# A change to a kernel

A Trainium2 kernel in raw Bass. Each change is traced through the code before it is run; then its result is given, and at the end why.

## The inputs

The reference program's inputs, by name, type and shape:

~~~text
L0_attn_x: float32 [32, 256, 128]
L0_attn_Wkqv: float32 [16, 128, 264]
L0_attn_bkqv: float32 [16, 264]
L0_attn_Wp: float32 [128, 128]
L0_attn_bp: float32 [128]
L0_ffn_gate_w: float32 [16, 128]
L0_ffn_e_bias: float32 [16]
L0_ffn_gate_proj: float32 [16, 64, 128]
L0_ffn_up_proj: float32 [16, 64, 128]
L0_ffn_down_proj: float32 [16, 128, 64]
L0_ffn_shared_gate_w: float32 [64, 128]
L0_ffn_shared_up_w: float32 [64, 128]
L0_ffn_shared_down_w: float32 [128, 64]
L1_attn_wq: float32 [128, 128]
L1_attn_wk: float32 [128, 128]
L1_attn_wv: float32 [128, 128]
L1_attn_wo: float32 [128, 128]
L1_ffn_w1: float32 [128, 512]
L1_ffn_b1: float32 [512]
L1_ffn_w2: float32 [512, 128]
L1_ffn_b2: float32 [128]
~~~

## The kernel

This version passes the check below. Parts that the changes do not touch are left out, as marked.

~~~python
from contextlib import ExitStack
import concourse.bass as bass
from concourse import mybir
ALU = mybir.AluOpType
ACT = mybir.ActivationFunctionType
F32 = mybir.dt.float32
BF16 = mybir.dt.bfloat16
F32R = mybir.dt.float32r
AX_X = mybir.AxisListType.X
P = 128
H = 16
DH = P // H
N = 256
TB = N // P
VW = DH + 1
LN_EPS = 1e-5
E = 16
INTER = 64
NG = 4
EG = E // NG
TOP_K = 4
TOPK_GROUP = 2
SCALING = 2.5
PAIRS = E // 2
BLOCKS = PAIRS + 1
CHUNK = 512
TC = CHUNK // P
WIDTH = 512
WB = WIDTH // P
PARTS = 3
BIG = 1e15
TINY = 1e-15
DEN_MIN = 1e-6
C_IDENT, C_MASK, C_ZSUM, C_LAST, C_SEL, C_WIDTH = 0, P, 2 * P, 3 * P, 4 * P, 4 * P + PAIRS * P
R_BP, R_EB, R_B2, R_WIDTH = 0, P, P + E, 2 * P + E
ROWS = 32
def after(engine, semaphore, count):
    if isinstance(count, int) and count <= 0:
        return
    engine.wait_ge(semaphore, count)
def pe_split_product(nc, out, hi, lo, other_hi, other_lo, stop):
    nc.tensor.matmul(out, hi, other_hi, start=True, stop=False)
    nc.tensor.matmul(out, hi, other_lo, start=False, stop=False)
    return nc.tensor.matmul(out, lo, other_hi, start=False, stop=stop)
class Names:
    def __init__(self, nc, stack):
        self.nc, self.stack = nc, stack
    def sb(self, name, shape, dt=F32):
        return self.stack.enter_context(self.nc.sbuf_tensor(name, shape, dt))
    def ps(self, name, shape, dt=F32):
        return self.stack.enter_context(self.nc.psum_tensor(name, shape, dt))
    def sem(self, name):
        return self.stack.enter_context(self.nc.semaphore(name))
def load_and_fold(nc, io, keep, tiles):
    with ExitStack() as stack:
        m = Names(nc, stack)
        consts = m.sb("consts_sb", [P, C_WIDTH])
# ... lines 58 to 90 left out
        for rows, pair in ((gate_rows, keep.gateT), (up_rows, keep.upT)):
# ... lines 92 to 94 left out
        down = down_cols[:, 0:E, :].rearrange("p (j e) i -> p j (e i)", e=2)
# ... lines 96 to 108 left out
        with nc.Block() as block:
            @block.sync
            def _(sp):
                sp.dma_start(keep.ident, io["consts"][:, C_IDENT:C_IDENT + P]).then_inc(consts_in, 16)
                sp.dma_start(consts[:, :], io["consts"]).then_inc(consts_in, 16)
# ... lines 114 to 145 left out
            def _(pool):
                nc.gpsimd.memset(ones_row[:, :], 1.0).then_inc(ones_set, 1)
                for part in keep.gateT + keep.upT:
                    nc.gpsimd.memset(part[:, PAIRS, INTER:P].bitcast(F32), 0.0).then_inc(ones_set, 1)
                nc.gpsimd.memset(keep.downT[:, PAIRS, :], 0.0).then_inc(ones_set, 1)
            @block.tensor
            def _(pe):
# ... lines 153 to 155 left out
                for n, (parts, cols, items, dst) in enumerate(jobs):
# ... lines 157 to 161 left out
                    for at, (c, lhsT, rhs) in enumerate(items):
                        if rhs is None:
                            rows = lhsT.shape[0]
                            last = nc.tensor.transpose(bank[i][0:parts, c], lhsT, keep.ident[0:rows, 0:rows])
                        else:
                            more = at > 0 and items[at - 1][0] == c
                            last = nc.tensor.matmul(bank[i][0:parts, c], lhsT, rhs, start=not more,
                                                    stop=at + 1 == len(items) or items[at + 1][0] != c)
                    last.then_inc(bank_full[i], 1)
            @block.vector
            def _(dve):
# ... lines 173 to 179 stand in the diff
                    dve.wait_ge(bank_full[i], count_at[i][n])
                    src = bank[i][0:parts, 0:cols]
                    scale = float(P) ** -0.5
                    if isinstance(dst, tuple):
                        hi, lo = dst
                        src = src.rearrange("p (a b) -> p a b", a=hi.shape[1])
                        scale = scale if n >= folds_from else 1.0
                        split += 1
                        dve.wait_ge(rounded, split)
                        ins = nc.vector.scalar_tensor_tensor(out=lo, in0=src, scalar=scale, in1=hi, op0=ALU.mult,
                                                             op1=ALU.subtract)
                    else:
# ... lines 192 to 195 left out
                        ins = nc.vector.tensor_copy(dst, src)
                    ins.then_inc(bank_read[i], 1)
# ... lines 198 to 202 left out
            def _(act):
# ... lines 204 to 212 left out
def rstd_of_all(nc, keep, tiles, name):
    with ExitStack() as stack:
        m = Names(nc, stack)
        std, eps = m.sb(f"std_{name}", [P, tiles]), m.sb(f"eps_{name}", [P, 1])
        eps_set, var_done, std_done = m.sem(f"eps_set_{name}"), m.sem(f"var_done_{name}"), m.sem(f"std_done_{name}")
        inverted = m.sem(f"inverted_{name}")
        with nc.Block() as block:
            @block.scalar
            def _(act):
                act.wait_ge(eps_set, 1)
                act.wait_ge(var_done, tiles)
                nc.scalar.activation(std[:, :], keep.mv[:, :, 1], ACT.Sqrt, bias=eps[:, 0:1]).then_inc(std_done, 1)
            @block.vector
            def _(dve):
                nc.vector.memset(eps[:, :], LN_EPS).then_inc(eps_set, 1)
                for t in range(tiles):
                    nc.vector.bn_aggr(keep.mv[:, t, :], keep.stats[:, t, :]).then_inc(var_done, 1)
                dve.wait_ge(std_done, 1)
                nc.vector.reciprocal(keep.rstd[:, :], std[:, :]).then_inc(inverted, 1)
                dve.wait_ge(inverted, 1)
                nc.vector.scalar_tensor_tensor(out=keep.shift[:, :], in0=keep.mv[:, :, 0], scalar=-1.0,
                                               in1=keep.rstd[:, :], op0=ALU.mult, op1=ALU.mult)
def causal_attention(nc, keep, batches):
    pairs = batches // 2
    PT = 2 * TB
# ... lines 238 to 246 left out
    with ExitStack() as stack:
        m = Names(nc, stack)
        xh = m.sb("xh0", [P, PT, P])
        xTs = m.sb("xTs0", [P, W2])
        ones = m.sb("ones0", [P, 4])
        x_hi = m.sb("x_hi", [P, 2, W2], F32R)
        x_lo = m.sb("x_lo", [P, 2, W2], F32R)
# ... lines 254 to 268 left out
        misc = m.ps("misc0", [P, 512])
        set_up, cleared = m.sem("set_up"), m.sem("cleared")
        xh_done, xh_turned, xTs_done = m.sem("xh_done"), m.sem("xh_turned"), m.sem("xTs_done")
        x_rounded, x_split, bp_added = m.sem("x_rounded"), m.sem("x_split"), m.sem("bp_added")
        v_ready, v_done = m.sem("v_ready"), m.sem("v_done")
        g_ready, g_taken, g_rounded, g_split = m.sem("g_ready"), m.sem("g_taken"), m.sem("g_rounded"), m.sem("g_split")
# ... lines 275 to 277 left out
        attn_turned, attnT_done, proj_ready, res_done = m.sem("attn_turned"), m.sem("attnT_done"), m.sem("proj_ready"), m.sem("res_done")
# ... lines 279 to 289 left out
        def pe_turn_x(pe, p):
            pe.wait_ge(xh_done, (p + 1) * PT)
            after(pe, res_done, p - 1)
            for t in range(PT):
                last = nc.tensor.transpose(misc[:, t * P:(t + 1) * P], xh[:, t, :], keep.ident)
            last.then_inc(xh_turned, 1)
# ... lines 296 to 369 left out
        def act_xT(act, p):
            act.wait_ge(xh_turned, p + 1)
            after(act, v_ready, p)
            after(act, x_split, p)
            nc.scalar.copy(xTs[:, :], misc[:, :]).then_inc(xTs_done, 1)
# ... lines 375 to 455 left out
        def dve_residual(dve, p):
            dve.wait_ge(proj_ready, p + 1)
            dve.wait_ge(bp_added, p + 1)
            xs = keep.x[:, bass.ds(p * PT, PT), :]
            nc.vector.tensor_tensor(xs, misc[:, :].rearrange("p (t d) -> p t d", t=PT), xs, ALU.add
                                    ).then_inc(res_done, 1)
        def dve_stats(dve, p):
            dve.wait_ge(res_done, p + 1)
            for t in range(PT):
                nc.vector.bn_stats(keep.stats[:, p * PT + t, :], keep.x[:, p * PT + t, :])
# ... lines 466 to 477 left out
        with nc.Block() as block:
            @block.tensor
            def _(pe):
# ... lines 481 to 518 left out
            def _(act):
# ... lines 520 to 539 left out
            def _(pool):
                nc.gpsimd.memset(xh[:, :, P - 1:P], 1.0).then_inc(set_up, 1)
# ... lines 542 to 561 left out
            def _(dve):
                dve_norm(dve, 0)
                def body(p, i, first, last):
                    for s in range(SLOTS):
# ... lines 566 to 572 left out
                        if not first:
# ... lines 574 to 577 left out
                            if s == PROJECT_AT + 1:
                                dve_stats(dve, p - 1)
# ... lines 580 to 583 left out
                    dve_turned(dve, END, s)
                dve_copy_o(dve, END, GROUPS - 1)
                for t in range(PT):
                    dve_normalise(dve, END, t)
                dve_residual(dve, END)
                dve_stats(dve, END)
def over_pairs(engine, pairs, body):
    body(0, True)
    if pairs > 1:
        body(1, False)
# ... lines 594 to 738 stand in the diff
        gated = m.sb("gated", [P, 2, CHUNK])
        inter = m.sb("inter", [P, 2, CHUNK])
# ... lines 741 to 790 stand in the diff
                                             x_hi[:, i, :], x_lo[:, i, :], True).then_inc(u_ready, 1)
# ... lines 792 to 864 stand in the diff
                                                        ALU.mult).then_inc(gated_done, 1)
                                dve.wait_ge(gated_done, c * PAIRS + j + 1)
                                dve.wait_ge(w_ready, c * PAIRS + j + 1)
                                nc.vector.tensor_tensor(inter[:, q, :], w_ps[q][:, :], gated[:, q, :],
                                                        ALU.mult).then_inc(inter_done, 1)
# ... lines 870 to 883 stand in the diff
    HP = H // 2
    PITCH = 64
    DROWS = 3 * DH + 4
    IROW, IROWS = 32, 6
    NORM_Q, NORM_K = 3 * DH, 3 * DH + 2
    W2 = 2 * N
    SPARE = 6
    RING = 12
    TURN = 3
    PRODUCTS = (0, 1, 2, 3)
# ... lines 894 to 897 left out
    with ExitStack() as stack:
        m = Names(nc, stack)
        xh = m.sb("xh3", [P, TB, P])
        xTs = m.sb("xTs3", [P, N])
# ... lines 902 to 918 left out
        misc = m.ps("misc3", [P, 512])
# ... lines 920 to 924 left out
        S_ = m.sem
        zeroed, v_cleared = S_("zeroed"), S_("v_cleared")
        xh_done, xh_turned, xT_done, qkv_ready = S_("xh_done3"), S_("xh_turned3"), S_("xT_done3"), S_("qkv_ready")
# ... lines 928 to 935 left out
        attn_turned, attnT_done, proj_ready, res_done = S_("attn_turned3"), S_("attnT_done3"), S_("proj_ready3"), S_("res_done3")
# ... lines 937 to 944 left out
        def pe_turn_x(pe, b):
            pe.wait_ge(xh_done, (b + 1) * TB)
            after(pe, res_done, b - 3)
            after(pe, hi_done, b * TB)
            after(pe, qkv_taken, b * TB)
            for j in range(TB):
                last = nc.tensor.transpose(misc[:, j * P:(j + 1) * P], xh[:, j, :], keep.ident)
            last.then_inc(xh_turned, 1)
        def pe_qkv(pe, b, j):
            pe.wait_ge(xT_done, b + 1)
# ... lines 955 to 958 left out
        def pe_turn_rows(pe, b, p):
# ... lines 960 to 962 left out
            for side in range(2):
                for j in range(TB):
                    at = (side * TB + j) * P
# ... lines 966 to 968 left out
        def pe_pairs(pe, b, p, i):
# ... lines 970 to 972 left out
            for j in range(TB):
                for ps, r0, n in ((d_ps, 0, DROWS), (i_ps, IROW, IROWS)):
                    for e in range(2):
                        at = slice(e * PITCH + r0, e * PITCH + r0 + n)
# ... lines 977 to 981 left out
        def pe_values(pe, b, g, i):
# ... lines 983 to 987 left out
            for j in range(TB):
                for q in range(GROUP):
                    out = o_ps[q * ROWS:(q + 1) * ROWS, (g % 2) * N:(g % 2 + 1) * N]
                    at = q % 2 * W2 + j * N
# ... lines 992 to 1014 left out
        def act_norm(act, b):
            after(act, xh_turned, b)
            for j in range(TB):
                t = b * TB + j
                nc.scalar.activation(xh[:, j, :], keep.x[:, t, :], ACT.Identity, bias=keep.shift_col(t),
                                     scale=keep.rstd_col(t)).then_inc(xh_done, 1)
        def act_xT(act, b):
            act.wait_ge(xh_turned, b + 1)
            after(act, qkv_ready, b * TB)
            nc.scalar.copy(xTs[:, :], misc[:, 0:N]).then_inc(xT_done, 1)
# ... lines 1025 to 1151 left out
        def dve_residual(dve, b):
            dve.wait_ge(proj_ready, b + 1)
            xs = keep.x[:, bass.ds(b * TB, TB), :]
            nc.vector.tensor_tensor(xs, misc[:, N:2 * N].rearrange("p (t d) -> p t d", t=TB), xs, ALU.add
                                    ).then_inc(res_done, 1)
        def dve_stats(dve, b):
            dve.wait_ge(res_done, b + 1)
            for j in range(TB):
                nc.vector.bn_stats(keep.stats[:, b * TB + j, :], keep.x[:, b * TB + j, :])
# ... lines 1161 to 1270 left out
                def body(b, i, one_before, two_before, three_before, one_after, two_after):
                    for p in PRODUCTS:
                        pool_product(pool, b, p, i)
                    for p in range(HP):
                        pool_sum(pool, b, p, i)
# ... lines 1276 to 1324 left out
def mlp(nc, io, keep, y_dram, tiles):
    pairs = tiles // (2 * TC)
    chunks = 2 * pairs
    with ExitStack() as stack:
        m = Names(nc, stack)
        xh = m.sb("xh4", [P, 2, TC, P])
        xTs = m.sb("xTs4", [P, 2, CHUNK])
# ... lines 1332 to 1335 left out
        x_ps = m.ps("x_ps4", [P, 512])
        h_ps = [m.ps(f"h_ps{i}", [P, 512]) for i in range(4)]
        y_ps = [m.ps(f"y_ps4{i}", [P, 512]) for i in range(2)]
        xh_done, xh_turned, xT_done = m.sem("xh_done4"), m.sem("xh_turned4"), m.sem("xT_done4")
# ... lines 1340 to 1343 left out
        with nc.Block() as block:
            @block.tensor
            def _(pe):
                def turn(c, i):
# ... lines 1348 to 1351 left out
                    last.then_inc(xh_turned, 1)
                def up(c, i, first):
                    pe.wait_ge(xT_done, c + 1)
# ... lines 1355 to 1359 left out
                def down(c, i):
# ... lines 1361 to 1369 left out
                def body(p, first):
                    for i in range(2):
                        c = 2 * p + i
                        turn(c, i)
                        if not (first and i == 0):
                            down(c - 1, 1 - i)
                        up(c, i, first)
# ... lines 1377 to 1379 left out
            def _(act):
                def body(p, first):
                    for i in range(2):
                        c = 2 * p + i
                        act.wait_ge(xh_turned, c + 1)
                        if not first:
                            act.wait_ge(h_ready, (c - 1) * WB)
                        nc.scalar.copy(xTs[:, i, :], x_ps[:, :]).then_inc(xT_done, 1)
                        for w in range(WB):
# ... lines 1389 to 1391 left out
                            nc.scalar.activation(hidden[:, i, w, :], h_ps[w][:, :], ACT.Relu,
                                                 bias=keep.b1T[:, w:w + 1]).then_inc(relu_done, 1)
                over_pairs(act, pairs, body)
            @block.vector
            def _(dve):
                b2 = keep.biases[:, R_B2:R_B2 + P].unsqueeze(1).to_broadcast([P, TC, P])
                def norm(c, i):
                    after(dve, xh_turned, c - 1)
                    for t in range(TC):
                        n = c * TC + t
                        nc.vector.tensor_scalar(xh[:, i, t, :], keep.x[:, n, :], keep.mv[:, n, 0:1],
                                                keep.rstd_col(n), ALU.subtract, ALU.mult).then_inc(xh_done, 1)
                def finish(p, i, first):
# ... lines 1405 to 1407 left out
                    nc.vector.tensor_tensor(y[:, i, :, :], keep.x[:, bass.ds(c * TC, TC), :], b2,
                                            ALU.add).then_inc(bias_added, 1)
                    dve.wait_ge(bias_added, c + 1)
                    dve.wait_ge(y_ready, c + 1)
                    nc.vector.tensor_tensor(y[:, i, :, :], y_ps[i][:, :].rearrange("p (t d) -> p t d", t=TC),
                                            y[:, i, :, :], ALU.add).then_inc(y_done, 1)
                def body(p, first):
                    norm(2 * p, 0)
                    if not first:
                        finish(p - 1, 1, False)
                    norm(2 * p + 1, 1)
                    finish(p, 0, first)
# ... lines 1420 to 1422 left out
            def _(sp):
# ... lines 1424 to 1426 left out
                def body(p, first):
                    for i in range(2):
                        c = 2 * p + i
                        sp.wait_ge(y_done, c + 1)
                        sp.dma_start(dram[:, bass.ds(c * TC, TC), :], y[:, i, :, :]).then_inc(stored[i], 16)
                over_pairs(sp, pairs, body)
                for i in range(2):
                    sp.wait_ge(stored[i], 16 * pairs)
class Kept:
    def __init__(self, m, tiles):
        self.x = m.sb("x", [P, tiles, P])
        self.mv = m.sb("mv", [P, tiles, 2])
        self.rstd = m.sb("rstd", [P, tiles])
        self.shift = m.sb("shift", [P, tiles])
        self.stats = m.sb("stats", [P, tiles, 6])
        self.ident_f = m.sb("ident", [P, P])
        self.ident = self.ident_f[:, :]
        self.ident_bf = m.sb("ident_bf", [P, P], BF16)
        self.biases = m.sb("biases", [P, R_WIDTH])
        self.qkvoT = m.sb("qkvoT", [P, 4, P])
# ... lines 1447 to 1453 stand in the diff
        self.wp = m.sb("wp", [P, P])
        self.gateT = tuple(m.sb(f"gateT_{part}", [P, BLOCKS, P], F32R) for part in ("hi", "lo"))
        self.upT = tuple(m.sb(f"upT_{part}", [P, BLOCKS, P], F32R) for part in ("hi", "lo"))
        self.downT = m.sb("downT", [P, BLOCKS, P])
        self.routerT = m.sb("routerT", [P, E])
    def shift_col(self, t):
# ... lines 1460 to 1469 stand in the diff
        keep = Kept(Names(nc, stack), tiles)
        with ExitStack() as first:
            keep.first_block(Names(nc, first))
            load_and_fold(nc, io, keep, tiles)
            rstd_of_all(nc, keep, tiles, "attn")
# ... lines 1475 to 1484 stand in the diff
        if stop >= 4:
            rstd_of_all(nc, keep, tiles, "mlp")
            mlp(nc, io, keep, out, tiles)
            return
        stored = stack.enter_context(nc.semaphore("stored"))
        with nc.Block() as block:
            @block.sync
            def _(sp):
                y = out.rearrange("b (j p) d -> p (b j) d", p=P)
                sp.dma_start(y, keep.x[:, :, :]).then_inc(stored, 16)
                sp.wait_ge(stored, 16)
def constants():
    import numpy as np
    c = np.zeros((P, C_WIDTH), np.float32)
# ... lines 1499 to 1504 left out
    for part in range(PARTS):
# ... lines 1506 to 1528 left out
~~~

## The check

Each version is built for the chip and then run in the instruction-level simulator with its race detector on. The run must end, and the outputs must be finite and agree with the reference within bounds. A version can fail by a data race, a semaphore race, a deadlock, NaN or inf, wrong values, a read of memory that it has not written, or a refusal by the build. The simulator fills memory that was never written with NaN and refuses most reads of bytes that still belong to an earlier tile.

## Change 1, to the kernel above

~~~diff
--- before.py
+++ after.py
@@ -173,7 +173,7 @@
                 dve.wait_ge(consts_in, 32)
                 nc.vector.tensor_copy(keep.ident_bf[:, :], keep.ident)
                 nc.vector.tensor_copy(keep.mask_bf[:, :], consts[:, C_MASK:C_MASK + P])
-                nc.vector.tensor_copy(keep.sel_bf[:, :], consts[0:PARTS * E, C_SEL:C_WIDTH])
+                nc.vector.tensor_copy(keep.sel[:, :], consts[0:2 * E, C_SEL:C_WIDTH])
                 split = 0
                 for n, (parts, cols, items, dst) in enumerate(jobs):
                     i = n % 4
@@ -594,145 +594,41 @@
     if pairs > 2:
         with engine.Fori(2, pairs) as p:
             body(p, False)
-def route(nc, keep, wide, tiles):
+def over_pairs_ahead(engine, pairs, body):
+    body(0, True, pairs > 1)
+    if pairs > 2:
+        with engine.Fori(1, pairs - 1) as p:
+            body(p, False, True)
+    if pairs > 1:
+        body(pairs - 1, False, False)
+def moe(nc, keep, tiles):
     pairs = tiles // (2 * TC)
+    chunks = 2 * pairs
+    T2 = 2 * TC
+    PARTS_OF_ROUTE = 11
+    TAKEN = (0, 4, 16, 23, 29, 35, 41, 47, 53, 59, 62, 68)
+    STEPS = TAKEN[-1]
+    TURN_AT, LOGITS_AT, WEIGHTS_AT = (1, 3), (2, 4), 6
+    SCORE_AT, SPLIT_AT, ROUTE_AT = 5, (2, 14), 6
     with ExitStack() as stack:
         m = Names(nc, stack)
         xh = m.sb("xh1", [P, 2, TC, P])
         xTs = m.sb("xTs1", [P, 2, CHUNK])
-        logits = m.sb("logits", [P, tiles, E])
-        score = m.sb("score", [P, tiles, E])
-        choice = m.sb("choice", [P, tiles, E])
-        rank = m.sb("rank", [P, tiles, E])
-        test = m.sb("test", [P, tiles, E])
-        hi2 = m.sb("hi2", [P, tiles, NG, 2])
-        sum2 = m.sb("sum2", [P, tiles, NG, 2])
-        gscore = m.sb("gscore", [P, tiles, NG])
-        grank = m.sb("grank", [P, tiles, NG])
-        gtest = m.sb("gtest", [P, tiles, NG])
-        total = m.sb("total", [P, tiles])
-        inv = m.sb("inv", [P, tiles])
-        x_ps = [m.ps(f"x_ps{i}", [P, 512]) for i in range(2)]
-        l_ps = [m.ps(f"l_ps{i}", [P, 512]) for i in range(2)]
-        xh_done, xh_turned = m.sem("xh_done1"), m.sem("xh_turned1")
-        xTs_done, xT_done = m.sem("xTs_done1"), m.sem("xT_done1")
-        l_ready, l_copied = m.sem("l_ready"), m.sem("l_copied")
-        scored, step = m.sem("scored"), m.sem("route_step")
-        with nc.Block() as block:
-            @block.tensor
-            def _(pe):
-                def body(p, first):
-                    for i in range(2):
-                        c = 2 * p + i
-                        pe.wait_ge(xh_done, (c + 1) * TC)
-                        if not first:
-                            pe.wait_ge(xTs_done, c - 1)
-                            pe.wait_ge(xT_done, c - 1)
-                        for t in range(TC):
-                            last = nc.tensor.transpose(x_ps[i][:, t * P:(t + 1) * P], xh[:, i, t, :], keep.ident)
-                        last.then_inc(xh_turned, 1)
-                        pe.wait_ge(xTs_done, c + 1)
-                        if not first:
-                            pe.wait_ge(l_copied, c - 1)
-                        for t in range(TC):
-                            last = nc.tensor.matmul(l_ps[i][:, t * E:(t + 1) * E], xTs[:, i, t * P:(t + 1) * P],
-                                                    keep.routerT[:, :], start=True, stop=True)
-                        last.then_inc(l_ready, 1)
-                over_pairs(pe, pairs, body)
-            @block.scalar
-            def _(act):
-                def body(p, first):
-                    for i in range(2):
-                        c = 2 * p + i
-                        act.wait_ge(xh_turned, c + 1)
-                        if not first:
-                            act.wait_ge(l_ready, c - 1)
-                        nc.scalar.copy(xTs[:, i, :], x_ps[i][:, :]).then_inc(xTs_done, 1)
-                        act.wait_ge(xTs_done, c + 1)
-                        nc.scalar.copy(wide.xT[:, c, :], xTs[:, i, :]).then_inc(xT_done, 1)
-                over_pairs(act, pairs, body)
-                act.wait_ge(l_copied, 2 * pairs)
-                nc.scalar.activation(score[:, :, :], logits[:, :, :], ACT.Sigmoid).then_inc(scored, 1)
-            @block.vector
-            def _(dve):
-                def norm(c, i):
-                    for t in range(TC):
-                        n = c * TC + t
-                        nc.vector.tensor_scalar(xh[:, i, t, :], keep.x[:, n, :], keep.mv[:, n, 0:1],
-                                                keep.rstd_col(n), ALU.subtract, ALU.mult).then_inc(xh_done, 1)
-                def body(p, first):
-                    for i in range(2):
-                        c = 2 * p + i
-                        if not first:
-                            dve.wait_ge(xh_turned, c - 1)
-                        norm(c, i)
-                    for i in range(2):
-                        c = 2 * p + i
-                        dve.wait_ge(l_ready, c + 1)
-                        nc.vector.tensor_copy(logits[:, bass.ds(c * TC, TC), :],
-                                              l_ps[i][:, 0:TC * E].rearrange("p (t e) -> p t e", t=TC)
-                                              ).then_inc(l_copied, 1)
-                over_pairs(dve, pairs, body)
-                steps = [0]
-                def then(ins):
-                    steps[0] += 1
-                    ins.then_inc(step, 1)
-                    dve.wait_ge(step, steps[0])
-                v = nc.vector
-                dve.wait_ge(scored, 1)
-                bias = keep.biases[:, R_EB:R_EB + E].unsqueeze(1).to_broadcast([P, tiles, E])
-                then(v.tensor_tensor(choice[:, :, :], score[:, :, :], bias, ALU.add))
-                quad = choice[:, :, :].rearrange("p t (g h a) -> p t g h a", g=NG, h=2)
-                flat = lambda ap: ap.rearrange("p t g h -> p (t g h)")
-                half = choice[:, :, :].rearrange("p t (q a) -> p (t q) a", a=2)
-                hi2f, sum2f = flat(hi2[:, :, :, :]), flat(sum2[:, :, :, :])
-                v.tensor_tensor(hi2f, half[:, :, 0], half[:, :, 1], ALU.max)
-                then(v.tensor_tensor(sum2f, half[:, :, 0], half[:, :, 1], ALU.add))
-                hi2p = hi2[:, :, :, :].rearrange("p t g h -> p (t g) h")
-                sum2p = sum2[:, :, :, :].rearrange("p t g h -> p (t g) h")
-                gs = gscore[:, :, :].rearrange("p t g -> p (t g)")
-                gt = gtest[:, :, :].rearrange("p t g -> p (t g)")
-                v.tensor_tensor(gs, hi2p[:, :, 0], hi2p[:, :, 1], ALU.add)
-                then(v.tensor_tensor(gt, sum2p[:, :, 0], sum2p[:, :, 1], ALU.max))
-                then(v.tensor_tensor(gs, gs, gt, ALU.max))
-                def ranks(values, rank, test, width):
-                    for e in range(width):
-                        ins = v.memset(rank[:, :, e:e + 1], float(width - 1 - e))
-                    then(ins)
-                    for d in range(1, width):
-                        lo, hi = slice(0, width - d), slice(d, width)
-                        then(v.tensor_tensor(test[:, :, lo], values[:, :, lo], values[:, :, hi], ALU.is_ge))
-                        then(v.tensor_tensor(rank[:, :, lo], rank[:, :, lo], test[:, :, lo], ALU.subtract))
-                        then(v.tensor_tensor(rank[:, :, hi], rank[:, :, hi], test[:, :, lo], ALU.add))
-                ranks(gscore, grank, gtest, NG)
-                then(v.tensor_scalar(gtest[:, :, :], grank[:, :, :], float(TOPK_GROUP), None, ALU.is_lt))
-                grouped = choice[:, :, :].rearrange("p t (g a) -> p (t g) a", g=NG)
-                then(v.tensor_tensor(grouped, grouped,
-                                     gtest[:, :, :].rearrange("p t g -> p (t g)").unsqueeze(2)
-                                     .to_broadcast([P, tiles * NG, EG]), ALU.mult))
-                ranks(choice, rank, test, E)
-                then(v.scalar_tensor_tensor(out=test[:, :, :], in0=rank[:, :, :], scalar=float(TOP_K),
-                                            in1=score[:, :, :], op0=ALU.is_lt, op1=ALU.mult))
-                then(v.tensor_reduce(total[:, :], test[:, :, :], AX_X, ALU.add))
-                then(v.tensor_scalar(total[:, :], total[:, :], 1e-20, None, ALU.add))
-                then(v.reciprocal(inv[:, :], total[:, :]))
-                then(v.scalar_tensor_tensor(out=rank[:, :, :], in0=test[:, :, :], scalar=SCALING,
-                                            in1=inv[:, :].unsqueeze(2).to_broadcast([P, tiles, E]),
-                                            op0=ALU.mult, op1=ALU.mult))
-                v.memset(wide.weight[:, tiles:tiles + TC, :], 0.0)
-                v.memset(wide.xT[:, tiles // TC, :], 0.0)
-                for part in range(PARTS):
-                    w = wide.weight[:, 0:tiles, part * E:(part + 1) * E]
-                    then(v.tensor_copy(w, rank[:, :, :]))
-                    if part < PARTS - 1:
-                        then(v.tensor_tensor(rank[:, :, :], rank[:, :, :], w, ALU.subtract))
-def experts(nc, keep, wide, tiles):
-    pairs = tiles // (2 * TC)
-    chunks = 2 * pairs
-    with ExitStack() as stack:
-        m = Names(nc, stack)
-        wst = m.sb("wst", [P, 2, TC, PARTS * E], BF16)
-        wT = m.sb("wT", [PARTS * E, 2, CHUNK], BF16)
+        logits = m.sb("logits", [P, T2, E])
+        score = m.sb("score", [P, T2, E])
+        choice = m.sb("choice", [P, T2, E])
+        rank = m.sb("rank", [P, T2, E])
+        test = m.sb("test", [P, T2, E])
+        hi2 = m.sb("hi2", [P, T2, NG, 2])
+        sum2 = m.sb("sum2", [P, T2, NG, 2])
+        gscore = m.sb("gscore", [P, T2, NG])
+        grank = m.sb("grank", [P, T2, NG])
+        gtest = m.sb("gtest", [P, T2, NG])
+        total = m.sb("total", [P, T2])
+        inv = m.sb("inv", [P, T2])
+        level = m.sb("level", [P, E])
+        wst = m.sb("wst", [P, T2, 2 * E], F32R)
+        wT = m.sb("wT", [2 * E, 2, CHUNK], F32R)
         x_hi = m.sb("x_hi2", [P, 2, CHUNK], F32R)
         x_lo = m.sb("x_lo2", [P, 2, CHUNK], F32R)
         act_g = m.sb("act_g", [P, 2, CHUNK])
@@ -741,50 +637,156 @@
         g_ps = [m.ps(f"eg_ps{i}", [P, 512]) for i in range(2)]
         u_ps = [m.ps(f"eu_ps{i}", [P, 512]) for i in range(2)]
         w_ps = [m.ps(f"ew_ps{i}", [P, 512]) for i in range(2)]
-        wT_ps = m.ps("wT_ps", [P, 1024], BF16)
+        misc = m.ps("misc1", [P, 512])
         y_ps = m.ps("y_ps", [P, 512])
+        xh_done, xh_turned, xTs_done = m.sem("xh_done1"), m.sem("xh_turned1"), m.sem("xTs_done1")
+        l_ready, l_copied, scored = m.sem("l_ready"), m.sem("l_copied"), m.sem("scored")
+        levels_set, step, wst_done = m.sem("levels_set"), m.sem("route_step"), m.sem("wst_done")
+        w_turned, wT_done = m.sem("w_turned"), m.sem("wT_done")
         x_rounded, x_split = m.sem("x_rounded2"), m.sem("x_split")
-        wst_done, w_turned, wT_done = m.sem("wst_done"), m.sem("w_turned"), m.sem("wT_done")
         g_ready, u_ready, w_ready = m.sem("eg_ready"), m.sem("eu_ready"), m.sem("ew_ready")
         silu_done, gated_done, inter_done = m.sem("silu_done"), m.sem("gated_done"), m.sem("inter_done")
         down_done, res_done = m.sem("down_done"), m.sem("res_done2")
+        def pe_turn_x(pe, c, i):
+            pe.wait_ge(xh_done, (c + 1) * TC)
+            if i == 0:
+                after(pe, wT_done, c - 1)
+            else:
+                pe.wait_ge(l_copied, c)
+            for t in range(TC):
+                last = nc.tensor.transpose(misc[:, t * P:(t + 1) * P], xh[:, i, t, :], keep.ident)
+            last.then_inc(xh_turned, 1)
+        def pe_logits(pe, c, i):
+            pe.wait_ge(xTs_done, c + 1)
+            for t in range(TC):
+                last = nc.tensor.matmul(misc[:, t * E:(t + 1) * E], xTs[:, i, t * P:(t + 1) * P], keep.routerT[:, :],
+                                        start=True, stop=True)
+            last.then_inc(l_ready, 1)
+        def pe_turn_weights(pe, c, i, routed):
+            pe.wait_ge(wst_done, routed)
+            after(pe, wT_done, c)
+            pe.wait_ge(l_copied, 2 * routed)
+            for t in range(TC):
+                last = nc.tensor.transpose(misc[0:2 * E, t * P:(t + 1) * P], wst[:, i * TC + t, :].bitcast(F32), keep.ident)
+            last.then_inc(w_turned, 1)
+        def pe_down(pe, n, j, q, c, first):
+            pe.wait_ge(inter_done, n + 1)
+            if j == 0 and not first:
+                pe.wait_ge(res_done, c)
+            for t in range(TC):
+                last = nc.tensor.matmul(y_ps[:, t * P:(t + 1) * P], inter[:, q, t * P:(t + 1) * P],
+                                        keep.downT[:, j, :], start=(j == 0 and t == 0),
+                                        stop=(j == BLOCKS - 1), skip_group_check=True)
+            last.then_inc(down_done, 1)
+        def act_norm(act, c, i):
+            after(act, xh_turned, c - 1)
+            for t in range(TC):
+                n = c * TC + t
+                nc.scalar.activation(xh[:, i, t, :], keep.x[:, n, :], ACT.Identity, bias=keep.shift_col(n),
+                                     scale=keep.rstd_col(n)).then_inc(xh_done, 1)
+        def act_xT(act, c, i):
+            act.wait_ge(xh_turned, c + 1)
+            after(act, x_split, c - 1)
+            after(act, l_ready, c - 1)
+            nc.scalar.copy(xTs[:, i, :], misc[:, :]).then_inc(xTs_done, 1)
+        def act_logits(act, c, i):
+            act.wait_ge(l_ready, c + 1)
+            nc.scalar.copy(logits[:, i * TC:(i + 1) * TC, :], misc[:, 0:TC * E].rearrange("p (t e) -> p t e", t=TC)
+                           ).then_inc(l_copied, 1)
+        def act_score(act, r):
+            act.wait_ge(l_copied, 2 * r + 2)
+            after(act, wst_done, r)
+            nc.scalar.activation(score[:, :, :], logits[:, :, :], ACT.Sigmoid).then_inc(scored, 1)
+        def act_wT(act, c, i):
+            act.wait_ge(w_turned, c + 1)
+            after(act, w_ready, (c - 1) * PAIRS)
+            nc.scalar.copy(wT[:, i, :], misc[0:2 * E, :]).then_inc(wT_done, 1)
+        def dve_route(dve, r, part):
+            taken = [r * STEPS + TAKEN[part]]
+            def then(ins):
+                taken[0] += 1
+                ins.then_inc(step, 1)
+                dve.wait_ge(step, taken[0])
+            v = nc.vector
+            def ranks(values, rank, test, width, distances):
+                if distances[0] == 1:
+                    first = level[:, E - width:E].unsqueeze(1).to_broadcast([P, T2, width])
+                    then(v.tensor_copy(rank[:, :, :], first))
+                for d in distances:
+                    lo, hi = slice(0, width - d), slice(d, width)
+                    then(v.tensor_tensor(test[:, :, lo], values[:, :, lo], values[:, :, hi], ALU.is_ge))
+                    then(v.tensor_tensor(rank[:, :, lo], rank[:, :, lo], test[:, :, lo], ALU.subtract))
+                    then(v.tensor_tensor(rank[:, :, hi], rank[:, :, hi], test[:, :, lo], ALU.add))
+            gs = gscore[:, :, :].rearrange("p t g -> p (t g)")
+            gt = gtest[:, :, :].rearrange("p t g -> p (t g)")
+            if part == 0:
+                dve.wait_ge(scored, r + 1)
+                bias = keep.biases[:, R_EB:R_EB + E].unsqueeze(1).to_broadcast([P, T2, E])
+                then(v.tensor_tensor(choice[:, :, :], score[:, :, :], bias, ALU.add))
+                half = choice[:, :, :].rearrange("p t (q a) -> p (t q) a", a=2)
+                hi2f = hi2[:, :, :, :].rearrange("p t g h -> p (t g h)")
+                sum2f = sum2[:, :, :, :].rearrange("p t g h -> p (t g h)")
+                v.tensor_tensor(hi2f, half[:, :, 0], half[:, :, 1], ALU.max)
+                then(v.tensor_tensor(sum2f, half[:, :, 0], half[:, :, 1], ALU.add))
+                hi2p = hi2[:, :, :, :].rearrange("p t g h -> p (t g) h")
+                sum2p = sum2[:, :, :, :].rearrange("p t g h -> p (t g) h")
+                v.tensor_tensor(gs, hi2p[:, :, 0], hi2p[:, :, 1], ALU.add)
+                then(v.tensor_tensor(gt, sum2p[:, :, 0], sum2p[:, :, 1], ALU.max))
+                then(v.tensor_tensor(gs, gs, gt, ALU.max))
+            elif part == 1:
+                ranks(gscore, grank, gtest, NG, range(1, NG))
+                then(v.tensor_scalar(gtest[:, :, :], grank[:, :, :], float(TOPK_GROUP), None, ALU.is_lt))
+                grouped = choice[:, :, :].rearrange("p t (g a) -> p (t g) a", g=NG)
+                then(v.tensor_tensor(grouped, grouped, gt.unsqueeze(2).to_broadcast([P, T2 * NG, EG]), ALU.mult))
+            elif part < PARTS_OF_ROUTE - 1:
+                ranks(choice, rank, test, E, range(2 * part - 3, min(2 * part - 1, E)))
+            else:
+                then(v.scalar_tensor_tensor(out=test[:, :, :], in0=rank[:, :, :], scalar=float(TOP_K),
+                                            in1=score[:, :, :], op0=ALU.is_lt, op1=ALU.mult))
+                then(v.tensor_reduce(total[:, :], test[:, :, :], AX_X, ALU.add))
+                then(v.tensor_scalar(total[:, :], total[:, :], 1e-20, None, ALU.add))
+                then(v.reciprocal(inv[:, :], total[:, :]))
+                then(v.scalar_tensor_tensor(out=rank[:, :, :], in0=test[:, :, :], scalar=SCALING,
+                                            in1=inv[:, :].unsqueeze(2).to_broadcast([P, T2, E]),
+                                            op0=ALU.mult, op1=ALU.mult))
+                after(dve, w_turned, 2 * r)
+                then(v.tensor_copy(wst[:, :, 0:E], rank[:, :, :]))
+                v.tensor_tensor(wst[:, :, E:2 * E], rank[:, :, :], wst[:, :, 0:E], ALU.subtract).then_inc(wst_done, 1)
+            assert taken[0] == r * STEPS + TAKEN[part + 1] if isinstance(r, int) else True
+        def dve_split_x(dve, c, i):
+            dve.wait_ge(xTs_done, c + 1)
+            after(dve, u_ready, (c - 1) * BLOCKS)
+            nc.vector.tensor_copy(x_hi[:, i, :], xTs[:, i, :]).then_inc(x_rounded, 1)
+            dve.wait_ge(x_rounded, c + 1)
+            nc.vector.tensor_tensor(x_lo[:, i, :], xTs[:, i, :], x_hi[:, i, :], ALU.subtract).then_inc(x_split, 1)
+        def dve_residual(dve, c):
+            dve.wait_ge(down_done, (c + 1) * BLOCKS)
+            xs = keep.x[:, bass.ds(c * TC, TC), :]
+            nc.vector.tensor_tensor(xs, y_ps[:, :].rearrange("p (t d) -> p t d", t=TC), xs, ALU.add).then_inc(res_done, 1)
+        def dve_stats(c):
+            for t in range(TC):
+                nc.vector.bn_stats(keep.stats[:, c * TC + t, :], keep.x[:, c * TC + t, :])
         with nc.Block() as block:
             @block.tensor
             def _(pe):
-                def weights_staged(c):
-                    pe.wait_ge(wst_done, c + 1)
-                    after(pe, wT_done, c)
-                def turn_weights(i):
-                    for t in range(TC):
-                        last = nc.tensor.transpose(wT_ps[0:PARTS * E, t * P:(t + 1) * P], wst[:, i, t, :],
-                                                   keep.ident_bf[:, :])
-                    last.then_inc(w_turned, 1)
-                def down(n, j, q, c, first):
-                    pe.wait_ge(inter_done, n + 1)
-                    if j == 0 and not first:
-                        pe.wait_ge(res_done, c)
-                    for t in range(TC):
-                        last = nc.tensor.matmul(y_ps[:, t * P:(t + 1) * P], inter[:, q, t * P:(t + 1) * P],
-                                                keep.downT[:, j, :], start=(j == 0 and t == 0),
-                                                stop=(j == BLOCKS - 1), skip_group_check=True)
-                    last.then_inc(down_done, 1)
-                def body(p, first):
+                for c in range(2):
+                    pe_turn_x(pe, c, c)
+                    pe_logits(pe, c, c)
+                pe_turn_weights(pe, 0, 0, 1)
+                def body(p, first, ahead):
                     for i in range(2):
                         c = 2 * p + i
                         for j in range(BLOCKS):
-                            q = (i * BLOCKS + j) % 2
+                            at = i * BLOCKS + j
+                            q = at % 2
                             n = c * BLOCKS + j
                             early = first and i == 0
-                            if j == 6:
-                                weights_staged(c + 1)
                             if not (early and j < 2):
                                 pe.wait_ge(silu_done, n - 1)
                             if j == 0:
                                 pe.wait_ge(x_split, c + 1)
                             pe_split_product(nc, g_ps[q][:, :], keep.gateT[0][:, j, :], keep.gateT[1][:, j, :],
                                              x_hi[:, i, :], x_lo[:, i, :], True).then_inc(g_ready, 1)
-                            if j == 6:
-                                turn_weights(1 - i)
                             if not (early and j < 2):
                                 pe.wait_ge(inter_done, n - 1)
                             pe_split_product(nc, u_ps[q][:, :], keep.upT[0][:, j, :], keep.upT[1][:, j, :],
@@ -792,73 +794,85 @@
                             if j < PAIRS:
                                 if j == 0:
                                     pe.wait_ge(wT_done, c + 1)
-                                nc.tensor.matmul(w_ps[q][:, :], keep.sel_bf[:, j * P:(j + 1) * P], wT[:, i, :],
+                                nc.tensor.matmul(w_ps[q][:, :], keep.sel[:, j * P:(j + 1) * P], wT[:, i, :],
                                                  start=True, stop=True).then_inc(w_ready, 1)
+                            if ahead and at in TURN_AT:
+                                pe_turn_x(pe, 2 * p + 2 + TURN_AT.index(at), TURN_AT.index(at))
+                            if ahead and at in LOGITS_AT:
+                                pe_logits(pe, 2 * p + 2 + LOGITS_AT.index(at), LOGITS_AT.index(at))
+                            if at == WEIGHTS_AT:
+                                pe_turn_weights(pe, c + 1, 1, p + 2 if ahead else pairs)
                             if j > 0:
-                                down(n - 1, j - 1, 1 - q, c, early)
+                                pe_down(pe, n - 1, j - 1, 1 - q, c, early)
                             elif not early:
-                                down(n - 1, BLOCKS - 1, 1 - q, c - 1, False)
-                weights_staged(0)
-                turn_weights(0)
-                over_pairs(pe, pairs, body)
-                down(chunks * BLOCKS - 1, BLOCKS - 1, 1, chunks - 1, False)
+                                pe_down(pe, n - 1, BLOCKS - 1, 1 - q, c - 1, False)
+                    if ahead:
+                        pe_turn_weights(pe, 2 * p + 2, 0, p + 2)
+                over_pairs_ahead(pe, pairs, body)
+                pe_down(pe, chunks * BLOCKS - 1, BLOCKS - 1, 1, chunks - 1, False)
             @block.scalar
             def _(act):
-                def copy_weights(c, i):
-                    act.wait_ge(w_turned, c + 1)
-                    after(act, w_ready, (c - 1) * PAIRS)
-                    nc.scalar.copy(wT[:, i, :], wT_ps[0:PARTS * E, 0:CHUNK]).then_inc(wT_done, 1)
-                def body(p, first):
+                for c in range(2):
+                    act_norm(act, c, c)
+                for c in range(2):
+                    act_xT(act, c, c)
+                    act_logits(act, c, c)
+                act_score(act, 0)
+                act_wT(act, 0, 0)
+                def body(p, first, ahead):
                     for i in range(2):
                         c = 2 * p + i
                         for j in range(BLOCKS):
-                            if j == 7:
-                                copy_weights(c + 1, 1 - i)
-                            q = (i * BLOCKS + j) % 2
+                            at = i * BLOCKS + j
+                            q = at % 2
                             n = c * BLOCKS + j
+                            if ahead:
+                                if at < 2:
+                                    act_norm(act, 2 * p + 2 + at, at)
+                                if at - 1 in TURN_AT:
+                                    act_xT(act, 2 * p + 2 + TURN_AT.index(at - 1), TURN_AT.index(at - 1))
+                                if at - 1 in LOGITS_AT:
+                                    act_logits(act, 2 * p + 2 + LOGITS_AT.index(at - 1), LOGITS_AT.index(at - 1))
+                            if at == WEIGHTS_AT + 1:
+                                act_wT(act, c + 1, 1)
                             act.wait_ge(g_ready, n + 1)
                             if not (first and i == 0 and j < 2):
                                 act.wait_ge(inter_done, n - 1)
                             nc.scalar.activation(act_g[:, q, :], g_ps[q][:, :], ACT.Silu).then_inc(silu_done, 1)
-                copy_weights(0, 0)
-                over_pairs(act, pairs, body)
+                            if ahead and at == SCORE_AT:
+                                act_score(act, p + 1)
+                    if ahead:
+                        act_wT(act, 2 * p + 2, 0)
+                over_pairs_ahead(act, pairs, body)
+            @block.gpsimd
+            def _(pool):
+                for e in range(E):
+                    nc.gpsimd.memset(level[:, e:e + 1], float(E - 1 - e)).then_inc(levels_set, 1)
             @block.vector
             def _(dve):
-                def stage_weights(c, i):
-                    after(dve, w_turned, c - 1)
-                    nc.vector.tensor_copy(wst[:, i, :, :], wide.weight[:, bass.ds(c * TC, TC), :]).then_inc(wst_done, 1)
-                def split_x(c, i):
-                    after(dve, u_ready, (c - 1) * BLOCKS)
-                    nc.vector.tensor_copy(x_hi[:, i, :], wide.xT[:, c, :]).then_inc(x_rounded, 1)
-                    dve.wait_ge(x_rounded, c + 1)
-                    nc.vector.tensor_tensor(x_lo[:, i, :], wide.xT[:, c, :], x_hi[:, i, :], ALU.subtract
-                                            ).then_inc(x_split, 1)
-                def residual(c):
-                    dve.wait_ge(down_done, (c + 1) * BLOCKS)
-                    nc.vector.tensor_tensor(keep.x[:, bass.ds(c * TC, TC), :],
-                                            y_ps[:, :].rearrange("p (t d) -> p t d", t=TC),
-                                            keep.x[:, bass.ds(c * TC, TC), :], ALU.add).then_inc(res_done, 1)
-                def statistics(c):
-                    for t in range(TC):
-                        nc.vector.bn_stats(keep.stats[:, c * TC + t, :], keep.x[:, c * TC + t, :])
-                def body(p, first):
+                dve_split_x(dve, 0, 0)
+                dve.wait_ge(levels_set, E)
+                for part in range(PARTS_OF_ROUTE):
+                    dve_route(dve, 0, part)
+                def body(p, first, ahead):
                     for i in range(2):
                         c = 2 * p + i
                         for j in range(BLOCKS):
-                            q = (i * BLOCKS + j) % 2
+                            at = i * BLOCKS + j
+                            q = at % 2
                             n = c * BLOCKS + j
-                            if j == 1 and not (first and i == 0):
-                                residual(c - 1)
-                            if j == 4:
-                                stage_weights(c + 1, 1 - i)
-                            if j == 5:
-                                split_x(c + 1, 1 - i)
+                            early = first and i == 0
+                            if j == 1 and not early:
+                                dve_residual(dve, c - 1)
+                            if at == SPLIT_AT[0]:
+                                dve_split_x(dve, 2 * p + 1, 1)
+                            if ahead and at == SPLIT_AT[1]:
+                                dve_split_x(dve, 2 * p + 2, 0)
                             dve.wait_ge(silu_done, n + 1)
                             dve.wait_ge(u_ready, n + 1)
-                            early = first and i == 0 and j < 2
-                            if not early:
+                            if not (early and j < 2):
                                 dve.wait_ge(down_done, n - 1)
-                            if j == 2 and not (first and i == 0):
+                            if j == 2 and not early:
                                 dve.wait_ge(res_done, c)
                             if j < PAIRS:
                                 nc.vector.tensor_tensor(gated[:, q, :], u_ps[q][:, :], act_g[:, q, :],
@@ -870,14 +884,14 @@
                             else:
                                 nc.vector.tensor_tensor(inter[:, q, :], u_ps[q][:, :], act_g[:, q, :],
                                                         ALU.mult).then_inc(inter_done, 1)
-                            if j == 2 and not (first and i == 0):
-                                statistics(c - 1)
-                split_x(0, 0)
-                stage_weights(0, 0)
-                over_pairs(dve, pairs, body)
-                residual(chunks - 1)
+                            if j == 2 and not early:
+                                dve_stats(c - 1)
+                            if ahead and 0 <= at - ROUTE_AT < PARTS_OF_ROUTE:
+                                dve_route(dve, p + 1, at - ROUTE_AT)
+                over_pairs_ahead(dve, pairs, body)
+                dve_residual(dve, chunks - 1)
                 dve.wait_ge(res_done, chunks)
-                statistics(chunks - 1)
+                dve_stats(chunks - 1)
 def hyperbolic_attention(nc, keep, batches):
     GROUP = 4
     GROUPS = H // GROUP
@@ -1447,7 +1461,7 @@
         self.b1T = m.sb("b1T", [P, WB])
     def first_block(self, m):
         self.mask_bf = m.sb("mask_bf", [P, P], BF16)
-        self.sel_bf = m.sb("sel_bf", [PARTS * E, PAIRS * P], BF16)
+        self.sel = m.sb("sel", [2 * E, PAIRS * P], F32R)
         self.fold_hi = m.sb("fold_hi", [P, H, P], F32R)
         self.fold_lo = m.sb("fold_lo", [P, H, P], F32R)
         self.wv0 = m.sb("wv0", [P, P])
@@ -1460,10 +1474,6 @@
         return self.shift[:, bass.ds(t, 1)] if not isinstance(t, int) else self.shift[:, t:t + 1]
     def rstd_col(self, t):
         return self.rstd[:, bass.ds(t, 1)] if not isinstance(t, int) else self.rstd[:, t:t + 1]
-class Wide:
-    def __init__(self, m, tiles):
-        self.xT = m.sb("xT_all", [P, tiles // TC + 1, CHUNK])
-        self.weight = m.sb("weight", [P, tiles + TC, PARTS * E], BF16)
 def two_blocks(nc, io, out, batches, stop=9):
     tiles = batches * TB
     with ExitStack() as stack:
@@ -1475,10 +1485,8 @@
             if stop >= 1:
                 causal_attention(nc, keep, batches)
             if stop >= 2:
-                wide = Wide(Names(nc, first), tiles)
                 rstd_of_all(nc, keep, tiles, "moe")
-                route(nc, keep, wide, tiles)
-                experts(nc, keep, wide, tiles)
+                moe(nc, keep, tiles)
         if stop >= 3:
             rstd_of_all(nc, keep, tiles, "hyp")
             hyperbolic_attention(nc, keep, batches)
~~~

### Trace

1. Hunks in order.
   - The fold's vector stream: `sel_bf` becomes `keep.sel`, rows `0:2 * E` = 0:32.
   - `route` and `experts` become `moe`, with `over_pairs_ahead`. Routing buffers shrink to T2 = 8 tiles; `level`, `wst` and `wT` are new, the last two F32R with 2E = 32 columns or rows.
   - `wT_ps` becomes `misc` (one fp32 bank). New helpers appear for PE, ACT and DVE, with semaphores `levels_set`, `wst_done` (now one per pair) and `l_copied` (one per chunk).
   - PE body: `sel`, turns at block slots 1 and 3, logits at 2 and 4, weights at 6 and after the body.
   - ACT body: norm, copies and score. Pool fills `level`. DVE body: split at 2 and 14, route parts at 6 to 16.
   - `Kept.sel` is F32R [32, 1024]; `Wide` goes; `two_blocks` calls `moe`.

2. Banks and operands. `g_ps`, `u_ps`, `w_ps` take two banks each, `misc` and `y_ps` one each: 8 of the 8 that the Trainium skill gives PSUM. Both operands of the `keep.sel` × `wT` matmul are F32R, K = 32, N = 512, one bank. `wst` is turned through `.bitcast(F32)` against the fp32 identity, output `misc[0:32, ...]`. Pool writes only `level` in SBUF. DVE's one PSUM input per instruction is kept. SBUF gains `xh` and `xTs` (4 KiB each) living beside the experts' buffers and small tensors, while `xT_all` and `weight`, sized by `tiles`, go.

3. New names before first read. `level[e]` = 15 − e, and `level[:, E - width:E]` starts at width − 1, as the removed memsets did; DVE waits `levels_set` 16 before route 0. `keep.sel` is written in the fold, whose block ends before `moe`. `keep.shift` is written in `rstd_of_all`, also a block that ends first. `wst` and `wT` are written before the PE reads, subject to the waits below.

4. Do the `TAKEN` constants match the steps? Part 0 makes 4. Part 1 makes 1 + 3·3 + 2 = 12, giving 16. Part 2 covers distances 1, 2: 1 + 6 = 7, giving 23. Parts 3 to 8 make 6 each: 29, 35, 41, 47, 53, 59. Part 9 covers distance 15 only: 3, giving 62. Part 10 makes 6 `then` calls: 68. All match; `STEPS` = 68 and the `step` waits continue across pairs.

5. Prologue. PE turns chunk 0 after `xh_done` 4; ACT copies `misc` (`xTs_done` 1); PE logits overwrite `misc`; ACT copies (`l_copied` 1); PE turns chunk 1 on `pe.wait_ge(l_copied, c)` with c = 1. After chunk 1, `l_copied` is 2, `act_score(0)` runs, DVE routes pair 0 and raises `wst_done` to 1. `pe_turn_weights(pe, 0, 0, 1)` asks `wst_done` 1 and `l_copied` 2; ACT makes `wT_done` 1. DVE's `dve_split_x(dve, 0, 0)` needs only `xTs_done` 1. The prologue finishes, every use of `misc` handed over by a semaphore.

6. Reuse of `xTs`, `xh` and `score` in pair 0 with `ahead`. `act_norm(2, 0)` asks `xh_turned` 1, `act_norm(3, 1)` asks 2. `act_xT(2, 0)` asks `x_split` 1 and `l_ready` 1, both met in the prologue. `act_xT(3, 1)` asks `x_split` 2, given by DVE at slot 2 from `dve_split_x(dve, 2 * p + 1, 1)`. `act_score(1)` asks `l_copied` 4 and `wst_done` 1, so route 0 has finished reading `score`. These close.

7. PE in pair 0, slots 1 to 4. Slot 1: `pe_turn_x(2, 0)` asks `xh_done` 12 and `wT_done` 1. Slot 2: logits 2. Slot 3: `pe_turn_x(3, 1)` asks `xh_done` 16 and `l_copied` 3. Slot 4: logits 3. ACT matches at slots 2 to 5, so `l_copied` reaches 4, and after its Silu of slot 5 ACT scores pair 1 (`scored` 2). No cycle so far.

8. PE at slot 6: `pe_turn_weights(pe, c + 1, 1, p + 2 if ahead else pairs)`. With p = 0, c = 0 and `ahead`, this turns the weights of chunk 1, the second half of route 0's `wst`. The call's `routed` is 2. It feeds two waits: `pe.wait_ge(l_copied, 2 * routed)`, asking 4, and `pe.wait_ge(wst_done, routed)`, asking 2. The former fits the four chunks already through `misc`. Can the latter be met?

9. `wst_done` is raised only by the last line of route part 10, once per route. Value 2 therefore needs the end of `dve_route(dve, 1, 10)`. In that part stands `after(dve, w_turned, 2 * r)`, with r = 1 asking `w_turned` 2. `w_turned` is raised only at the end of `pe_turn_weights`; chunk 0 made it 1, and the second increment is the very call that PE has not passed. PE waits for `wst_done` 2, which waits for `w_turned` 2, which waits for PE.

10. A second cycle is met sooner in time. DVE reaches part 10 of route 1 only at slot 16 (`at - ROUTE_AT` = 10). At slot 7 it first waits `silu_done` 8, which needs `g_ready` 8 from PE slot 7. PE stands in slot 6, ahead of its slot 7 product in program order. So DVE stops after part 0 of route 1 with `wst_done` at 1; ACT stops at slot 7 in `act_wT(act, 1, 1)`, waiting `w_turned` 2. All three engines are blocked whatever the timing.

11. When does this apply? `over_pairs_ahead` passes `pairs > 1` as `ahead` in the first body. For one pair the call gets `routed = pairs` = 1, which route 0 satisfies. The trip also fails for a middle p: `routed` = p + 2 against p + 1 completed routes. For the last pair `pairs` = p + 1 is right. The call that passes the number of batches is not in the printed lines; the kernel's `Fori` and its ahead path are built for several pairs.

12. The remaining call after the body, `pe_turn_weights(pe, 2 * p + 2, 0, p + 2)`, would be right, since route p + 1 is complete there. `dve_split_x` at slot 14 asks `xTs_done` 2p + 3 and `u_ready` 18p + 9, and both come from slots before it. `inter`, `gated` and `y_ps` keep their waits. Nothing there fails earlier.

13. Weighing. No illegal operand, unwritten read or unordered access was found before slot 6 of the first pair. The wait on `wst_done` 2 for weights of route 0 is certain on every schedule with two or more pairs. The only escape is a check with a single pair, which is improbable. The forecast is that the kernel hangs in `moe` with PE at slot 6, DVE and ACT at slot 7.

Verdict before the run: it deadlocks (chance of passing: 4 in 100).

### Result

The version deadlocked.

~~~text
DeadlockException: Deadlock detected!
simulate(): machine quiescent with 6 timeline(s) still parked — deadlock:
  Core 0: DVE waits for ACT, ACT waits for PE, PE waits for DVE.
  The program has branches, so an instruction said to be still to come may never run.
  Core 0: DVE is stuck at I-8692 (EventSemaphore, just before kernel.py:878): silu_done (Sem172) is 7 and must be >= 8. ACT I-8104 (Activation, kernel.py:841) would add 1, but comes 2 instructions after I-8101, where ACT is stuck; 46 more instructions would add to it.
  Core 0: ACT is stuck at I-8101 (TensorCopy, kernel.py:703): w_turned (Sem165) is 1 and must be >= 2. PE I-7241 (Matmult, kernel.py:670) would add 1, but comes 4 instructions after I-7237, where PE is stuck; 4 more instructions would add to it.
  Core 0: PE is stuck at I-7237 (EventSemaphore, just before kernel.py:670): wst_done (Sem164) is 1 and must be >= 2. DVE I-8898 (TensorTensor, kernel.py:754) would add 1, but comes 119 instructions after I-8692, where DVE is stuck; 1 more instruction would add to it.
  Core 0: PL is stuck at I-9700 (EventSemaphore, just after kernel.py:850): barrier_Pool_Activation_PE_DVE_SP_gather (Sem96) is 1 and must be >= 4. SP I-9787 (Drain) would add 1, but comes 1 instruction after I-9698, where SP is stuck; 18 more instructions would add to it.
  Core 0: SP is stuck at I-9698 (EventSemaphore): barrier_Pool_Activation_PE_DVE_SP_release (Sem97) is 0 and must be >= 1. PL I-9701 (EventSemaphore) would add 4, but comes 1 instruction after I-9700, where PL is stuck; 4 more instructions would add to it.
~~~

## Trying a fix

Steps 8 to 10 found this: PE's I-7237 wants `wst_done` 2 while it is 1, ACT's I-8101 wants `w_turned` 2, DVE's I-8692 wants `silu_done` 8. The one argument `routed` must be split: `wst_done` p + 1 for the staged weights, `l_copied` 2p + 4 for the reuse of `misc`.

~~~diff
--- before.py
+++ after.py
@@ -663,8 +663,8 @@
                                         start=True, stop=True)
             last.then_inc(l_ready, 1)
-        def pe_turn_weights(pe, c, i, routed):
+        def pe_turn_weights(pe, c, i, routed, ahead=False):
             pe.wait_ge(wst_done, routed)
             after(pe, wT_done, c)
-            pe.wait_ge(l_copied, 2 * routed)
+            pe.wait_ge(l_copied, 2 * (routed + 1) if ahead else 2 * routed)
             for t in range(TC):
                 last = nc.tensor.transpose(misc[0:2 * E, t * P:(t + 1) * P], wst[:, i * TC + t, :].bitcast(F32), keep.ident)
@@ -802,5 +802,5 @@
                                 pe_logits(pe, 2 * p + 2 + LOGITS_AT.index(at), LOGITS_AT.index(at))
                             if at == WEIGHTS_AT:
-                                pe_turn_weights(pe, c + 1, 1, p + 2 if ahead else pairs)
+                                pe_turn_weights(pe, c + 1, 1, p + 1, ahead)
                             if j > 0:
                                 pe_down(pe, n - 1, j - 1, 1 - q, c, early)
~~~

Route p has ended before body p, so PE passes slot 6, raises `w_turned` to 2p + 2 and frees ACT and later route part 10. The `l_copied` count stays 2p + 4 with `ahead` and 2 * `pairs` in the last body, so `misc` is still handed over. Both other calls keep their counts. The risk is a fault that the hang hid, in the loop's register counts, in a later reuse of a buffer, or in the left-out constants behind `keep.sel`. Chance of passing: 85 in 100.

The patched version passed the check.

The run confirms that asking `wst_done` for p + 1 at slot 6 ends the hang, and that nothing behind it fails this check; the patched version was not run on a chip. The patch cures the fault: the guard on `misc` keeps its count, and no overlap and no part of the change is given up. The call after the body was already right, as step 12 says, so no other place needs mending.

## Why change 1 failed

The rule comes from the code: a wait must not need an increment that lies behind itself, and its count must cover the write or the read that has to end before what it guards: here ACT's copies out of `misc` for `l_copied`, and the route that wrote the staged half of `wst` for `wst_done`. Before the change `weights_staged` asked `wst_done` chunk by chunk, DVE staged chunk 0 before the loop and each later chunk at slot 4, and `wT_ps` had a bank of its own, so no count had to serve a shared bank too. A chip would hang too, since the engines run their own in-order streams joined only by semaphores.

The trace in hindsight. The forecast was right, by the right cause. Steps 8 to 10 decided it, and they hold. Step 1 is loose in calling `wst` and `wT` new, since `experts` already had both as BF16 and the change gives them another shape and type. Step 9's cycle through `w_turned` 2 is real in the code, but DVE did not get that far; the patched version lacks it, as PE there turns chunk 1 on `wst_done` 1. The result settles step 11's doubt: more than one pair was run. Step 2's space sum was not formed; the failing version got past the build. What lies beyond slot 7 of the first pair ran only in the patched version, which differs in one parameter of `pe_turn_weights`, its wait on `l_copied` and its call at slot 6.

To carry over. When a change pipelines one stage ahead and a single count feeds two waits, work out for each wait which iteration's write or read has to end before what it guards, and check that the awaited increment does not come after the wait through the other engines.
